# A change to a kernel

A Trainium2 kernel in raw Bass. Each change is traced through the code before it is run; then its result is given, and at the end why.

## The inputs

From the reference program:

~~~python
kernel_name = 'mk_gnn_preln_d4_gnn_r64_c71d2c'
~~~

The reference program's inputs, by name, type and shape:

~~~text
x: float32 [100000, 128]
src: int32 [50000]
dst: int32 [50000]
edge_attr_64: float32 [50000, 64]
edge_weight: float32 [50000]
L0_gnn_W1: float32 [320, 256]
L0_gnn_b1: float32 [256]
L0_gnn_W2: float32 [256, 128]
L0_gnn_b2: float32 [128]
L1_gnn_W: float32 [128, 128]
L1_gnn_b: float32 [128]
L2_gnn_W1: float32 [128, 512]
L2_gnn_b1: float32 [512]
L2_gnn_W2: float32 [512, 128]
L2_gnn_b2: float32 [128]
L3_gnn_W: float32 [128, 128]
L3_gnn_b: float32 [128]
~~~

## The kernel

This version passes the check below. Parts that the changes do not touch are left out, as marked.

~~~python
import concourse.bass as bass
from concourse import mybir
from contextlib import ExitStack
F32 = mybir.dt.float32
F32R = mybir.dt.float32r
I32 = mybir.dt.int32
ALU = mybir.AluOpType
ACT = mybir.ActivationFunctionType
AX = mybir.AxisListType
D = 128
N = 100000
E = 50000
NODE_TURNS = -(-N // 512)
NP = NODE_TURNS * 512
EDGE_TURNS = -(-E // 512)
EP = EDGE_TURNS * 512
DUMMY = NP
NR = NP + 512
# ... lines 19 to 24 left out
TILES = WINDOW // 128
BLOCKS = WINDOW // BLOCK
HALF = NODE_TURNS // 2
# ... lines 28 to 31 left out
class Turn:
    def __init__(self, i, const, stride=0):
        self.i, self.const, self.stride = i, const, stride
        self.n = const if i is None else i * stride + const
    def slot(self, d=2):
        assert self.stride % d == 0
        return self.const % d
    def use(self, d=2):
        return self.const // d if self.i is None else i_times(self.i, self.stride // d) + self.const // d
    def first(self):
        return self.i is None and self.const == 0
def i_times(i, k):
    return i if k == 1 else i * k
class Part:
    def __init__(self, count, lag, step):
        self.count, self.lag, self.step = count, lag, step
def run(eng, part, oldest=4):
    unroll = 4 if part.count == NODE_TURNS else 2
    first = part.lag + oldest
    first += (part.count - first) % unroll
    def turn(const, i=None):
        def at(k):
            if i is None and not 0 <= const - k < part.count:
                return None
            return Turn(i, const - k, 0 if i is None else unroll)
        part.step(at)
    for c in range(first):
        turn(c)
    with eng.Fori(0, (part.count - first) // unroll) as i:
        for u in range(unroll):
            turn(first + u, i)
    for c in range(part.count, part.count + part.lag):
        turn(c)
def wait_past(eng, sem, value):
    if not isinstance(value, int) or value > 0:
        eng.wait_ge(sem, value)
class Steps:
    def __init__(self, eng, sem, per_turn):
        self.eng, self.sem, self.per_turn, self.turn, self.done = eng, sem, per_turn, None, 0
    def begin(self, turn):
        self.turn, self.done = turn, 0
    def inc(self, instruction):
        self.done += 1
        instruction.then_inc(self.sem, 1)
# ... lines 76 to 79 left out
def build(nc, x, src, dst, ea, ew, m1_w1, m1_b1, m1_w2, m1_b2, l1_w, l1_b, g_w1, g_b1, g_w2, g_b2, l3_w, l3_b, out):
    ctx = ExitStack()
    def sb(name, shape, dt=F32):
        return ctx.enter_context(nc.sbuf_tensor(name, shape, dt))
    def sem(name):
        return ctx.enter_context(nc.semaphore(name))
    def dram(name, shape, dt=F32):
        return nc.dram_tensor(name, shape, dt, kind="Internal").ap()
    with ctx:
        src_pad = dram("src_pad", [EP])
        dst_pad = dram("dst_pad", [EP])
        blocks = dram("blocks", [EP // BLOCK + BLOCKS, 3, BLOCK])
        x1 = dram("x1", [NR, D])
# ... lines 93 to 95 left out
        s2 = dram("s2", [NR, D])
        z2 = dram("z2", [NP, D])
        t2 = dram("t2", [NR, D])
# ... lines 99 to 101 left out
        rank = sb("rank", [128, 4, 512])
# ... lines 103 to 119 left out
        ones = sb("ones", [128, 128])
# ... lines 121 to 136 left out
        win_w = sb("win_w", [128, NODE_TURNS, TILES])
        w1s, w1d = sb("w1s", [128, 256]), sb("w1d", [128, 256])
# ... lines 139 to 145 stand in the diff
        gw1 = sb("gw1", [128, 512])
        gb1 = sb("gb1", [128, 4])
        gw2 = sb("gw2", [128, 4, 128])
# ... lines 149 to 157 stand in the diff
        leader = sb("leader", [128, EP // 128], I32)
        dinv = sb("dinv", [128, 4 * NODE_TURNS])
        rows = sb("rows", [128, 2, 8, 128])
# ... lines 161 to 168 stand in the diff
        wgidx = sb("wgidx", [128, 4, TILES], I32)
        sidx = sb("sidx", [128, 2, 4], I32)
        eq = sb("eq", [128, 2, 4, 512])
        junk = sb("junk", [128, 4, 512])
# ... lines 173 to 178 left out
        off = sb("off", [128, 4])
        off2 = sb("off2", [128, 4])
# ... lines 181 to 187 stand in the diff
        nb = sb("nb", [128, 4, 4 * DW])
        nt = sb("nt", [128, 4, 512])
# ... lines 190 to 201 left out
        bank = [ctx.enter_context(nc.psum_tensor(f"bank{i}", [128, 512], F32)) for i in range(8)]
# ... lines 203 to 213 left out
        x1_set = sem("x1_set")
        dummies_set = sem("dummy_rows_set")
# ... lines 216 to 267 left out
        mlp, wag, gc1, gc2, gra = Edge("mlp", lead=True), Edge("wag", lead=True), Edge("gc1", norm=False), Edge("gc2", norm=False), Edge("gra")
# ... lines 269 to 280 left out
        w_gcn = Windowed(gc1, n_gcn, 1, 1, w_x2)
        w_x3 = Windowed(gc2, n_x3, 2, 1, w_gcn)
        w_out = Windowed(gra, n_out, 1, 1, w_x3)
        ea_loaded = [sem(f"ea_loaded{u}") for u in range(2)]
        turned = sem("mlp_turned")
        turned_out = sem("mlp_turned_out")
# ... lines 287 to 293 stand in the diff
        product = sem("window_product")
        out_product = sem("window_out_product")
# ... lines 296 to 317 left out
        ghid_dve = sem("gcn_hidden_dve")
        ea_flat = ea.rearrange("e f -> (e f)")
# ... lines 320 to 326 stand in the diff
            return t.rearrange("p (s f) -> p s f", s=4)
        def row4(t):
            return t[:, :].rearrange("p (a f) -> p a f", a=1).to_broadcast([128, 4, 128])
        def each4(t, n):
            return t[:, bass.ds(n * 4, 4)].rearrange("p (s a) -> p s a", a=1).to_broadcast([128, 4, 128])
# ... lines 332 to 350 left out
        def rows4(t):
            return rows[:, :, :, :].rearrange("p u (v s) f -> p (u v) s f", s=4)[:, t.slot(4), :, :]
# ... lines 353 to 360 left out
        def _(sp):
            w = LIST
            sp.wait_ge(pad_ready, 3)
            for j, (of, lo) in enumerate(((src, 0), (dst, 0), (dst, 1))):
                whole = (E - lo) // w
                sp.dma_start(list_i[0:whole, j, :], of[lo:lo + whole * w].rearrange("(a b) -> a b", b=w)).then_inc(lists_in, 16)
                sp.dma_start(list_i[whole:whole + 1, j, 0:E - lo - whole * w], of[lo + whole * w:E].rearrange("(a b) -> a b", a=1)).then_inc(lists_in, 16)
            sp.dma_start(list_w[0:E // w, :], ew[0:E // w * w].rearrange("(a b) -> a b", b=w)).then_inc(lists_in, 16)
            sp.dma_start(list_w[E // w:E // w + 1, 0:E % w], ew[E // w * w:E].rearrange("(a b) -> a b", a=1)).then_inc(lists_in, 16)
            consts = [(w1s[:, :], m1_w1[0:128, :]), (w1d[:, :], m1_w1[128:256, :]), (w1e[:, :], m1_w1[256:320, :]),
# ... lines 371 to 387 stand in the diff
            in_blocks = blocks[0:EP // BLOCK, :, :].rearrange("(a r) j b -> a r j b", a=112)
            for j, of in enumerate((list_f[:, 0, :], list_f[:, 1, :], list_w[:, :])):
# ... lines 390 to 401 left out
            for to, wd in ((x1, D), (d1, DW), (s2, D), (t2, D), (s3, D)):
                sp.dma_start(to[DUMMY:NR, :].rearrange("(p r) f -> p (r f)", r=4), zero[:, 0:4 * wd]).then_inc(dummies_set, 16)
            def load_idx_row(e, of, t):
# ... lines 405 to 413 stand in the diff
                    flat = ea_flat[t.n * 512 * 64:E * 64]
                    sp.dma_start(to[:, 0, :], flat[0:256 * 64].rearrange("(p j) -> p j", p=128)).then_inc(ea_loaded[t.slot()], 16)
                    sp.dma_start(to[0:rest, 1, :], flat[256 * 64:].rearrange("(p j) -> p j", p=rest)).then_inc(ea_loaded[t.slot()], 16)
# ... lines 417 to 424 stand in the diff
                    for to, of in ((d1, d1_row[:, :, :].rearrange("p r f -> p (r f)")), (s3, zero[:, :])):
                        sp.dma_start(to[bass.ds(at(0).n * 1024, 1024), :].rearrange("(p r) f -> p (r f)", r=8), of).then_inc(targets_set, 16)
                run(sp, Part(EDGE_TURNS, 0, step))
            def idx_rows(e):
                return Part(EDGE_TURNS, 0, lambda at: load_idx_row(e, dst_pad, at(0)))
            def row_slots_free(e):
                return lambda: sp.wait_ge(e.row_read, EDGE_TURNS)
            def node_io(flow, inputs_read, ins, outs, sums=None):
                def step(at):
                    new = at(0)
                    if new:
                        if sums and new.first():
                            sp.wait_ge(sums.scattered, 64 * EDGE_TURNS)
                        wait_past(sp, inputs_read, new.n - 3)
                        for of, buf in ins:
                            sp.dma_start(buf[:, new.slot(4), 0:4 * of.shape[1]], nodes(of, new.n)).then_inc(node_loaded[new.slot(4)], 16)
# ... lines 441 to 474 left out
        def _(pool):
# ... lines 476 to 486 left out
            G.memset(rank[:, :, :], 1.0).then_inc(ready, 1)
# ... lines 488 to 490 left out
            for s in range(4):
                place = dict(base=256 * (s // 2) + s % 2, pattern=[[-1, 512]], channel_multiplier=2)
                G.affine_select(out=rank[:, s, :], in_=rank[:, s, :], compare_op=ALU.is_ge, fill=LATER, **place).then_inc(ready, 1)
                pool.wait_ge(ready, 4 + 2 * s)
                G.affine_select(out=rank[:, s, :], in_=rank[:, s, :], compare_op=ALU.not_equal, fill=0.0, **place).then_inc(ready, 1)
            G.iota(dummy_i[:, :], [[128, 4]], base=DUMMY, channel_multiplier=1).then_inc(ready, 1)
            def gate(*waits):
# ... lines 498 to 525 stand in the diff
                for h, buf in enumerate((na, nt)):
                    to = buf[0:HALF, :, :].rearrange("g u f -> g (u f)")
                    for j in range(BLOCKS):
                        pool.indirect_dma_start(to[:, 3 * BLOCK * j:3 * BLOCK * (j + 1)], None,
                                                blocks[:, :, :].rearrange("a j b -> a (j b)"),
# ... lines 531 to 537 stand in the diff
                    for u in range(4):
                        gate((node_stored[u], flow.stores_done))
                return wait
            def gathers(w, of, rows_read):
                def step(at):
                    t = at(0)
                    gate((w.gidx_ready, t.n + 1), (rows_read, t.n - 3))
                    for s in range(TILES):
                        pool.indirect_dma_start(rows4(t)[:, s, :], None, of,
                                                bass.IndirectOffsetOnAxis(ap=wgidx[:, t.slot(4), s:s + 1], axis=0))\
# ... lines 548 to 554 stand in the diff
                (x1_whole, gathers(w_x2, x1, wag.xn_ready)),
                (whole(w_x2), gathers(w_gcn, h2, split_ready)),
                (whole(w_gcn), gathers(w_x3, z2, gc2.summed)),
                (whole(w_x3), gathers(w_out, x3, gra.xn_ready)),
# ... lines 559 to 565 left out
        def _(dve):
            V = nc.vector
            V.memset(bias_rows[:, :, :], 0.0).then_inc(bias_rows_zeroed, 1)
            V.memset(bias_split[:, :, :], 0.0).then_inc(bias_rows_zeroed, 1)
            V.memset(w_f[:, :], 0.0).then_inc(w_zeroed, 1)
            V.memset(src_f[:, EP // 128:], 0.0).then_inc(spare_set, 1)
            V.memset(dst_f[:, EP // 128:], 0.0).then_inc(spare_set, 1)
            V.memset(last_blocks[:, 2, :], 0.0).then_inc(spare_set, 1)
            V.memset(win_src[:, NODE_TURNS:, :], 0.0).then_inc(counted, 1)
            V.memset(ones[:, :], 1.0).then_inc(counted, 1)
# ... lines 576 to 657 left out
            def set_gidx(e, n, slot, tabs):
                for j, tab in enumerate(tabs):
                    ins = V.tensor_scalar(gidx[:, slot, 4 * j:4 * j + 4], cols(tab, n), float(N - 1), None, ALU.min)
                ins.then_inc(e.gidx_ready, 1)
            def set_next_gidx(e, new, tabs):
                wait_past(dve, e.gathered[1 - new.slot()], 64 * len(tabs) * (new.use() + new.slot()))
                set_gidx(e, new.n + 1, 1 - new.slot(), tabs)
            def row_stats(steps, count, rows_of, st, mean_var, between=None):
                for s in range(count):
                    steps.inc(V.bn_stats(st[:, s, :], rows_of(s)))
                steps.wait()
# ... lines 669 to 672 left out
            def scale_and_bias(e, steps, t, count):
                dve.wait_ge(e.sd_ready, t.n + 1)
                steps.inc(V.reciprocal(rstd[:, t.slot(), 0:count], sd[:, t.slot(), 0:count]))
# ... lines 676 to 693 stand in the diff
                steps.inc(V.scalar_tensor_tensor(out=off2[:, :], in0=cnt[:, :], scalar=LATER, in1=off[:, :], op0=ALU.is_ge, op1=ALU.mult))
                steps.wait()
                return V.tensor_tensor(sidx[:, t.slot(), :], off2[:, :], key[:, t.slot(), :], ALU.add)
            steps = Steps(dve, mlp.dve, 8 + 1)
# ... lines 698 to 707 stand in the diff
                elif t:
                    lead_key(t)
                if t:
# ... lines 711 to 732 stand in the diff
                    set_gidx(then, 0, 0, (src_f,))
                return prepare
            def wag_step(at):
                new, old = at(0), at(1)
                if new:
                    wsteps.begin(new)
                    set_next_gidx(wag, new, (src_f,))
# ... lines 740 to 746 stand in the diff
                    wlead.end()
                if new:
                    dve.wait_ge(wag.gathered[new.slot()], 64 * (new.use() + 1))
                    row_stats(wsteps, 4, lambda s: rows[:, new.slot(), s, :], stats, mv[:, new.slot(), :, :],
                              lambda: wsteps.inc(copy_cols(key[:, new.slot(), :], cols(dst_f, new.n)))).then_inc(wag.var_ready, 1)
                if old:
                    wait_past(dve, aggT_psum, old.n)
                    dve.wait_ge(wag.xn_ready, old.n + 1)
                    V.tensor_tensor(xw[:, 0, :, :], xn[:, 0:4, :], each4(w_f, old.n), ALU.mult).then_inc(xw_ready, 1)
                if new:
# ... lines 757 to 763 stand in the diff
            wlead = Steps(dve, wag.dve_lead, 6 + 1)
            xsteps = Steps(dve, n_x2.dve, 4)
            xsteps2 = Steps(dve, x2_norm_steps, 3)
            def x2_step(at):
                new, old = at(0), at(1)
                if new:
# ... lines 770 to 776 left out
                    row_stats(xsteps, 4, lambda k: nt[:, s4, 128 * k:128 * k + 128], nstats, nmv[:, s, :, :],
                              lambda: V.tensor_copy(degree[:, s, :], by4(nb[:, s4, :])[:, :, D])).then_inc(n_x2.inputs_read, 1)
# ... lines 779 to 781 left out
            def x2_scale(t):
# ... lines 783 to 791 left out
                V.scalar_tensor_tensor(out=nnmr[:, s, :], in0=nmv[:, s, :, 0], scalar=-1.0, in1=nrstd[:, s, :],
                                       op0=ALU.mult, op1=ALU.mult).then_inc(x2_norm, 1)
                xsteps2.end()
            def plain_edges(e, norm):
                psteps = Steps(dve, e.dve, 1 + (5 if norm else 0))
                def step(at):
                    t, old = at(0), at(1)
                    if old:
                        wait_past(dve, e.scattered, 64 * (old.n - 1))
                        copy_cols(sidx[:, old.slot(), :], cols(leader, old.n)).then_inc(e.sidx_ready, 1)
# ... lines 802 to 807 left out
                    if norm:
                        dve.wait_ge(e.gathered[t.slot()], 64 * (t.use() + 1))
                        row_stats(psteps, 4, lambda s: rows[:, t.slot(), s, :], stats, mv[:, t.slot(), :, :], keys).then_inc(e.var_ready, 1)
                    else:
                        keys()
# ... lines 813 to 819 stand in the diff
                    dve.sem_inc(e.row_read, 1)
                    psteps.end()
                return Part(EDGE_TURNS, 1, step)
# ... lines 823 to 834 left out
            def z2_out(flow, t):
# ... lines 836 to 838 left out
                V.tensor_tensor(by4(no[:, s4, :]), by4(bank[5][:, :]), each4(dinv, t.n), ALU.mult).then_inc(n_gcn.result, 1)
# ... lines 840 to 923 left out
            def plain_windows(w, node_first, node_last, lag, eq_lag=0):
                def step(at):
# ... lines 926 to 932 left out
            def w_gcn_first(at):
# ... lines 934 to 937 left out
                if at(1):
                    t = at(1)
# ... lines 940 to 948 stand in the diff
            gsteps = Steps(dve, gc1.dve, 1)
            def w_gcn_last(at):
                t = at(3)
                if t:
                    s4 = t.slot(4)
                    gsteps.begin(t)
                    dve.wait_ge(gc1.summed, t.n + 1)
# ... lines 956 to 958 left out
                    V.tensor_tensor(by4(nt[:, s4, :]), by4(ntmp[:, t.slot(), :]), each4(dinv, t.n), ALU.mult).then_inc(n_gcn.inputs_read, 1)
# ... lines 960 to 1013 left out
        def _(act):
            S = nc.scalar
            act.wait_ge(loads, 16 * n_const)
            act.wait_ge(tables, 64)
            act.dma_start(x1[0:N, :].rearrange("(a r) f -> a (r f)", a=800), x.rearrange("(a r) f -> a (r f)", a=800)).then_inc(x1_set, 16)
            act.wait_ge(zero_ready, 2)
            act.dma_start(x1[N:NP, :].rearrange("(p r) f -> p (r f)", r=4), zero[0:(NP - N) // 4, 0:4 * D]).then_inc(x1_set, 16)
            def root(e, t, count):
                act.wait_ge(e.var_ready, t.n + 1)
                S.activation(sd[:, t.slot(), 0:count], mv[:, t.slot(), 0:count, 1], ACT.Sqrt, bias=eps_c[:, :]).then_inc(e.sd_ready, 1)
            def normalise(e, t, count, func, to=xn, of=None):
                of = rows[:, t.slot(), :, :] if of is None else of
                act.wait_ge(e.norm_ready, t.n + 1)
                for s in range(count):
                    ins = S.activation(to[:, s, :], of[:, s, :], func, bias=nmr[:, t.slot(), s:s + 1],
                                       scale=rstd[:, t.slot(), s:s + 1])
                ins.then_inc(e.xn_ready, 1)
            def sums_out(e, t, of, to):
                act.wait_ge(e.summed, t.n + 1)
                wait_past(act, e.scattered, 64 * (t.n - 1))
                S.activation(to[:, t.slot(), :, 0:D], by4(of[:, :]), ACT.Copy).then_inc(e.out_ready, 1)
# ... lines 1035 to 1040 stand in the diff
                        S.activation(ehid[:, c, :], bank[3 + c][:, :], ACT.Relu, bias=b1c[:, c:c + 1]).then_inc(hid_out, 1)
                if at(1):
                    for j, (to, of, func) in enumerate(((hTs, bank[0], ACT.Relu), (hTd, bank[1], ACT.Relu), (eT, bank[2], ACT.Copy))):
# ... lines 1044 to 1054 stand in the diff
                if at(1):
                    act.wait_ge(aggT_psum, at(1).n + 1)
                    S.activation(hTs[:, :], bank[0][:, :], ACT.Copy).then_inc(aggT_out, 1)
# ... lines 1058 to 1067 left out
            def x2_roots(t):
# ... lines 1069 to 1071 left out
                S.activation(nsd[:, s, 4:8], degree[:, s, :], ACT.Sqrt, bias=1.0).then_inc(nsd_ready, 1)
# ... lines 1073 to 1156 left out
        def _(pe):
            T = nc.tensor
# ... lines 1159 to 1162 left out
            for h in range(2):
                for nxt in range(2):
                    lo = HALF * h + nxt
# ... lines 1166 to 1169 left out
            T.transpose(bank[7][0:1, 0:128], lag_col[:, :], ident[:, :]).then_inc(lag_psum, 1)
# ... lines 1171 to 1173 left out
            for h, buf in enumerate((nb, no)):
                of = window_lists(buf)
                for l in range(3):
                    for s in range(TILES):
                        if n >= 4:
                            pe.wait_ge(win_out, n - 3)
                        T.transpose(bank[n % 4][:, 0:HALF], of[:, WINDOW * l + 128 * s:WINDOW * l + 128 * s + 128], ident[0:HALF, 0:HALF]).then_inc(win_psum, 1)
                        n += 1
            def turn_rows(to, of):
# ... lines 1183 to 1199 stand in the diff
                    for c in range(2):
                        f = slice(128 * c, 128 * c + 128)
                        T.matmul(bank[3 + c][:, :], w1s[:, f], hTs[:, :], start=True, stop=False)
                        T.matmul(bank[3 + c][:, :], w1d[:, f], hTd[:, :], start=False, stop=False)
                        T.matmul(bank[3 + c][:, :], w1e[:, f], eT[:, :], start=False, stop=True).then_inc(hid_psum, 1)
                if t1:
                    pe.wait_ge(ea_loaded[t1.slot()], 16 * (t1.use() + (2 if last_turn(t1) else 1)))
                    pe.wait_ge(mlp.xn_ready, t1.n + 1)
                    wait_past(pe, turned_out, 3 * t1.n)
                    turn_rows(bank[0], lambda s: xn[:, s, :]).then_inc(turned, 1)
                    turn_rows(bank[1], lambda s: xn[:, 4 + s, :]).then_inc(turned, 1)
# ... lines 1211 to 1230 stand in the diff
                    pe.wait_ge(xw_ready, t.n + 1)
                    pe.wait_ge(wag.eq_ready, t.n + 1)
                    wait_past(pe, aggT_out, t.n)
                    for s in range(4):
                        ins = T.matmul(bank[0][:, :], xw[:, 0, s, :], eq[:, t.slot(), s, :], start=(s == 0), stop=(s == 3))
                    ins.then_inc(aggT_psum, 1)
                    pe.wait_ge(aggT_out, t.n + 1)
                    wait_past(pe, wag.out_ready, t.n)
# ... lines 1239 to 1241 left out
                    ins.then_inc(wag.summed, 1)
            def plain_sums(e):
                def step(at):
                    t = at(0)
                    if t:
# ... lines 1247 to 1253 stand in the diff
                if new:
                    pe.wait_ge(n_gcn.inputs_read, new.n + 1)
# ... lines 1256 to 1271 left out
            def hidden(t, of):
                for c in range(4):
                    T.matmul(bank[1 + c][:, :], gw1[:, 128 * c:128 * c + 128], of, start=True, stop=True).then_inc(ghid_psum, 1)
            def gra_step(at):
                t = at(0)
                if t:
# ... lines 1278 to 1284 stand in the diff
                    pe.wait_ge(node_loaded[new.slot(4)], n_out.loaded(new))
                    wait_past(pe, n_out.turned_out, new.n)
# ... lines 1287 to 1300 left out
            def sumsT(w, t, of):
                wait_past(pe, w.sums_out, t.n - 1)
# ... lines 1303 to 1305 left out
            def w_x2_step(at):
                t = at(2)
                if t:
                    pe.wait_ge(wag.eq_ready, t.n + 1)
                    pe.wait_ge(xw_ready, t.n + 1)
                    sumsT(w_x2, t, xw[:, t.slot(), :, :])
                    for q in range(4):
                        for s in range(TILES):
                            ins = T.matmul(bank[4 + t.slot(4)][:, 2 * q:2 * q + 2], eq[:, t.slot(), s, 128 * q:128 * q + 128].bitcast(F32R), ones[:, 0:2].bitcast(F32R),
                                           start=(s == 0), stop=(s == TILES - 1))
                    ins.then_inc(w_x2.summed, 1)
                if at(3):
# ... lines 1318 to 1331 stand in the diff
                    T.matmul(bank[6 + t.slot()][:, f], ident[:, :], na[:, t.slot(4), f], start=True, stop=False)
                    for s in range(TILES):
                        ins = T.matmul(bank[6 + t.slot()][:, f], eq[:, t.slot(), s, f], rows4(t)[:, s, :], start=False, stop=(s == TILES - 1))
                return ins
            def w_gcn_step(at):
# ... lines 1337 to 1340 left out
                if at(2):
                    t = at(2)
# ... lines 1343 to 1349 stand in the diff
                    wait_past(pe, n_gcn.turned_out, t.n)
                    turn_rows(bank[0], lambda s: nt[:, t.slot(4), 128 * s:128 * s + 128]).then_inc(n_gcn.turned, 1)
                if at(5):
                    second_product(at(5))
            def w_x3_step(at):
                if at(1):
                    t = at(1)
                    pe.wait_ge(gc2.eq_ready, t.n + 1)
                    pe.wait_ge(w_x3.gathered[t.slot(4)], 16 * TILES * (t.use(4) + 1))
                    pe.wait_ge(node_loaded[t.slot(4)], w_x3.loaded(t))
                    wait_past(pe, gc2.out_ready, t.n - 1)
                    own_and_sums(t).then_inc(gc2.summed, 1)
            def w_out_step(at):
                t = at(2)
                if t:
                    pe.wait_ge(gra.eq_ready, t.n + 1)
                    pe.wait_ge(gra.xn_ready, t.n + 1)
                    sumsT(w_out, t, xn2(t)).then_inc(gra.summed, 1)
                if at(3):
                    pe.wait_ge(w_out.sums_out, at(3).n + 1)
# ... lines 1370 to 1403 left out
~~~

## The check

Each version is built for the chip and then run in the instruction-level simulator with its race detector on. The run must end, and the outputs must be finite and agree with the reference within bounds. A version can fail by a data race, a semaphore race, a deadlock, NaN or inf, wrong values, a read of memory that it has not written, or a refusal by the build. The simulator fills memory that was never written with NaN and refuses most reads of bytes that still belong to an earlier tile.

## Change 1, to the kernel above

~~~diff
--- before.py
+++ after.py
@@ -139,7 +139,6 @@
         w1e = sb("w1e", [64, 256])
         b1c = sb("b1c", [128, 2])
         w2c = sb("w2c", [128, 2, 128])
-        b2r = sb("b2r", [128, 128])
         l1w = sb("l1w", [128, 128])
         l1wT = sb("l1wT", [128, 128])
         l1b = sb("l1b", [128, 128])
@@ -149,9 +148,9 @@
         gb2 = sb("gb2", [128, 128])
         l3w = sb("l3w", [128, 128])
         l3b = sb("l3b", [128, 128])
-        bias_rows = sb("bias_rows", [128, 2, 128])
-        bias_high = sb("bias_high", [128, 2, 128])
-        bias_split = sb("bias_split", [128, 2, 128])
+        bias_rows = sb("bias_rows", [128, 3, 128])
+        bias_high = sb("bias_high", [128, 3, 128])
+        bias_split = sb("bias_split", [128, 3, 128])
         src_f = sb("src_f", [128, EP // 128 + 4])
         dst_f = sb("dst_f", [128, EP // 128 + 4])
         w_f = sb("w_f", [128, EP // 128])
@@ -161,8 +160,8 @@
         xn = sb("xn", [128, 8, 128])
         xw = sb("xw", [128, 2, 4, 128])
         eav = sb("eav", [128, 2, 4, 64])
-        high = sb("high", [128, 2, TILES, 128])
-        low = sb("low", [128, 2, TILES, 128])
+        high = sb("high", [128, 2, 4, 128])
+        low = sb("low", [128, 2, 4, 128])
         idx_row = sb("idx_row", [128, 2, 512])
         key = sb("key", [128, 2, 4])
         gidx = sb("gidx", [128, 2, 8], I32)
@@ -181,7 +180,6 @@
         hTs, hTd = sb("hTs", [128, 512]), sb("hTd", [128, 512])
         eT = sb("eT", [64, 512])
         ehid = sb("ehid", [128, 2, 512])
-        msg = sb("msg", [128, 4, 128])
         mout = sb("mout", [128, 2, 4, 128])
         dout = sb("dout", [128, 2, 4, DW])
         na = sb("na", [128, 4, 512])
@@ -287,7 +285,8 @@
         hid_psum = sem("mlp_hidden")
         hid_out = sem("mlp_hidden_out")
         msg_psum = sem("mlp_messages")
-        msg_out = sem("mlp_messages_out")
+        msg_high = sem("mlp_messages_high")
+        msg_split = sem("mlp_messages_split")
         split_steps = sem("gcn_split_steps")
         split_ready = sem("gcn_rows_split")
         gra_scale_steps = sem("gra_scale_steps")
@@ -320,7 +319,7 @@
         last_rows = N - (NODE_TURNS - 1) * 512
         full = (E // 256) * 256
         rest = (E - full) // 2
-        n_const = 18
+        n_const = 19
         def nodes(a, n, count=512):
             return a[bass.ds(n * 512, count), :].rearrange("(p k) f -> p (k f)", k=4)
         def by4(t):
@@ -371,17 +370,17 @@
                       (w2c[:, :, :], m1_w2.rearrange("(c p) n -> p c n", p=128)), (l1w[:, :], l1_w), (gw1[:, :], g_w1),
                       (gw2[:, :, :], g_w2.rearrange("(c p) n -> p c n", p=128)), (l3w[:, :], l3_w)]
             consts += [(to[:, :], of.rearrange("(a n) -> a n", a=1).to_broadcast([128, 128]))
-                       for to, of in ((b2r, m1_b2), (l1b, l1_b), (gb2, g_b2), (l3b, l3_b))]
+                       for to, of in ((l1b, l1_b), (gb2, g_b2), (l3b, l3_b))]
             for to, of in consts:
                 sp.dma_start(to, of).then_inc(loads, 16)
             with nc.allow_non_contiguous_dma(reason="bias vectors as columns, once"):
                 sp.dma_start(b1c[:, :], m1_b1.rearrange("(c p) -> p c", p=128)).then_inc(loads, 16)
                 sp.dma_start(gb1[:, :], g_b1.rearrange("(c p) -> p c", p=128)).then_inc(loads, 16)
             sp.wait_ge(bias_rows_zeroed, 2)
-            for j, of in enumerate((l1_b, l3_b)):
+            for j, of in enumerate((l1_b, l3_b, m1_b2)):
                 for p in (0, 32):
                     sp.dma_start(bias_rows[p:p + 1, j, :], of.rearrange("(a n) -> a n", a=1)).then_inc(loads, 16)
-            assert len(consts) + 6 == n_const
+            assert len(consts) + 8 == n_const
             sp.wait_ge(lists_float, 1)
             for j, to in enumerate((src_pad, dst_pad)):
                 sp.dma_start(to.rearrange("(a b) -> a b", b=w), list_f[:, j, :]).then_inc(lists_out, 16)
@@ -405,9 +404,7 @@
                 wait_past(sp, e.row_read, t.n - 1)
                 sp.dma_start(idx_row[:, t.slot(), :], of[bass.ds(t.n * 512, 512)].rearrange("(a n) -> a n", a=1).to_broadcast([128, 512]))\
                     .then_inc(e.row_loaded[t.slot()], 16)
-            def mlp_loads(at):
-                t = at(0)
-                load_idx_row(mlp, src_pad, t)
+            def load_attributes(t):
                 wait_past(sp, turned, 3 * (t.n - 1))
                 to = eav[:, t.slot(), :, :].rearrange("p (b k) f -> p b (k f)", k=2)
                 if last_turn(t):
@@ -417,8 +414,14 @@
                 else:
                     of = ea_flat[bass.ds(t.n * (512 * 64), 512 * 64)]
                     sp.dma_start(to, of.rearrange("(b p j) -> p b j", b=2, p=128)).then_inc(ea_loaded[t.slot()], 16)
-            run(sp, Part(EDGE_TURNS - 1, 0, mlp_loads))
-            mlp_loads(lambda k: Turn(None, EDGE_TURNS - 1))
+            def mlp_loads(at):
+                if at(0):
+                    load_attributes(at(0))
+                if at(1):
+                    load_idx_row(mlp, src_pad, at(1))
+            run(sp, Part(EDGE_TURNS - 1, 1, mlp_loads))
+            load_attributes(Turn(None, EDGE_TURNS - 1))
+            load_idx_row(mlp, src_pad, Turn(None, EDGE_TURNS - 1))
             def set_targets():
                 sp.wait_ge(d1_row_ready, 1)
                 def step(at):
@@ -498,28 +501,25 @@
                 for s, v in waits:
                     wait_past(pool, s, v)
                 pool.sem_inc(gates, 1)
-            def edge_step(e, of, tiles, rows_read, to, buf, lag, batches, target_set):
+            def edge_step(e, of, tiles, rows_read, to, buf, lag, target_set):
                 def step(at):
                     new, old = at(0), at(lag)
-                    for b in range(batches):
-                        if new:
-                            if b == 0:
-                                gate((e.gidx_ready, new.n + 1), (rows_read, new.n - 1))
-                            for s in range(b * tiles // batches, (b + 1) * tiles // batches):
-                                pool.indirect_dma_start(rows[:, new.slot(), s, :], None, of,
-                                                        bass.IndirectOffsetOnAxis(ap=gidx[:, new.slot(), s:s + 1], axis=0))\
-                                    .then_inc(e.gathered[new.slot()], 16)
-                        if old:
-                            if b == 0:
-                                gate((e.out_ready, old.n + 1), (e.sidx_ready, old.n + 1))
-                            if b == 0 and old.first():
-                                for s, v in target_set:
-                                    gate((s, v))
-                            else:
-                                gate((e.scattered, 64 * old.n + 64 // batches * b))
-                            for s in range(b * 4 // batches, (b + 1) * 4 // batches):
-                                pool.indirect_dma_start(to, bass.IndirectOffsetOnAxis(ap=sidx[:, old.slot(), s:s + 1], axis=0),
-                                                        buf[:, old.slot(), s, :], None, compute_op=ALU.add).then_inc(e.scattered, 16)
+                    if new:
+                        gate((e.gidx_ready, new.n + 1), (rows_read, new.n - 1))
+                        for s in range(tiles):
+                            pool.indirect_dma_start(rows[:, new.slot(), s, :], None, of,
+                                                    bass.IndirectOffsetOnAxis(ap=gidx[:, new.slot(), s:s + 1], axis=0))\
+                                .then_inc(e.gathered[new.slot()], 16)
+                    if old:
+                        gate((e.out_ready, old.n + 1), (e.sidx_ready, old.n + 1))
+                        if old.first():
+                            for s, v in target_set:
+                                gate((s, v))
+                        else:
+                            gate((e.scattered, 64 * old.n))
+                        for s in range(4):
+                            pool.indirect_dma_start(to, bass.IndirectOffsetOnAxis(ap=sidx[:, old.slot(), s:s + 1], axis=0),
+                                                    buf[:, old.slot(), s, :], None, compute_op=ALU.add).then_inc(e.scattered, 16)
                 return step, lag
             def gather_window_blocks():
                 gate((blocks_out, 64), (window_block_set, 2))
@@ -531,7 +531,7 @@
                                                 bass.IndirectOffsetOnAxis(ap=window_block[:, h, j:j + 1], axis=0))\
                             .then_inc(blocks_in, 16)
             gather_window_blocks()
-            step, lag = edge_step(mlp, x, 8, mlp.xn_ready, x1, mout, 5, 2, [(x1_set, 32), (dummies_set, 80)])
+            step, lag = edge_step(mlp, x, 8, mlp.xn_ready, x1, mout, 5, [(x1_set, 32), (dummies_set, 80)])
             run(pool, Part(EDGE_TURNS, lag, step))
             def whole(flow):
                 def wait():
@@ -548,7 +548,7 @@
                             .then_inc(w.gathered[t.slot(4)], 16)
                 return Part(NODE_TURNS, 0, step)
             def batches(e, of, rows_read, to, buf, target_set):
-                step, lag = edge_step(e, of, 4, rows_read, to, buf, 3, 1, target_set)
+                step, lag = edge_step(e, of, 4, rows_read, to, buf, 3, target_set)
                 return Part(EDGE_TURNS, lag, step)
             x1_whole = lambda: gate((mlp.scattered, 64 * EDGE_TURNS))
             passes(pool, nothing, [
@@ -676,18 +676,16 @@
                 steps.wait()
                 V.scalar_tensor_tensor(out=nmr[:, t.slot(), 0:count], in0=mv[:, t.slot(), 0:count, 0], scalar=-1.0,
                                        in1=rstd[:, t.slot(), 0:count], op0=ALU.mult, op1=ALU.mult).then_inc(e.norm_ready, 1)
-            def equalities(t, batch):
+            def equalities(t):
                 for s in range(4):
-                    lo = 256 * (s // 2) if batch == 256 else 0
-                    ins = V.tensor_scalar(eq[:, t.slot(), s, 0:batch].bitcast(F32R).rearrange("q (b k p) -> q b k p", k=2, p=128),
-                                          idx_row[:, t.slot(), lo:lo + batch].rearrange("q (b p k) -> q b k p", k=2, p=128),
+                    ins = V.tensor_scalar(eq[:, t.slot(), s, :].bitcast(F32R).rearrange("q (b k p) -> q b k p", k=2, p=128),
+                                          idx_row[:, t.slot(), :].rearrange("q (b p k) -> q b k p", k=2, p=128),
                                           key[:, t.slot(), s:s + 1], None, ALU.is_equal)
                 return ins
-            def leaders(steps, t, batch):
+            def leaders(steps, t):
                 for s in range(4):
-                    lo = 256 * (s // 2) if batch == 256 else 0
-                    steps.inc(V.scalar_tensor_tensor(out=junk[:, s, 0:batch], in0=idx_row[:, t.slot(), lo:lo + batch],
-                                                     scalar=key[:, t.slot(), s:s + 1], in1=rank[:, s, lo:lo + batch],
+                    steps.inc(V.scalar_tensor_tensor(out=junk[:, s, :], in0=idx_row[:, t.slot(), :],
+                                                     scalar=key[:, t.slot(), s:s + 1], in1=rank[:, s, :],
                                                      op0=ALU.is_equal, op1=ALU.mult, accum_out=cnt[:, s:s + 1]))
                 steps.inc(V.tensor_tensor(off[:, :], dummy_f[:, :], key[:, t.slot(), :], ALU.subtract))
                 steps.wait()
@@ -698,10 +696,15 @@
             lead = Steps(dve, mlp.dve_lead, 1 + 6)
             set_gidx(mlp, 0, 0, (src_f, dst_f))
             def mlp_step(at):
-                new, t = at(0), at(2)
+                new, t = at(0), at(3)
+                if new:
+                    set_next_gidx(mlp, new, (src_f, dst_f))
+                if t:
+                    dve.wait_ge(msg_high, t.n + 1)
+                    V.tensor_tensor(low[:, t.slot(), :, :].bitcast(F32R), by4(bank[5][:, :]), high[:, t.slot(), :, :], ALU.subtract)\
+                        .then_inc(msg_split, 1)
                 if new:
                     steps.begin(new)
-                    set_next_gidx(mlp, new, (src_f, dst_f))
                     dve.wait_ge(mlp.gathered[new.slot()], 128 * (new.use() + 1))
                     row_stats(steps, 8, lambda s: rows[:, new.slot(), s, :], stats, mv[:, new.slot(), :, :],
                               lambda: t and lead_key(t)).then_inc(mlp.var_ready, 1)
@@ -711,22 +714,20 @@
                     dve.wait_ge(mlp.row_loaded[t.slot()], 16 * (t.use() + 1))
                     wait_past(dve, mlp.summed, t.n - 1)
                     lead.wait()
-                    equalities(t, 256).then_inc(mlp.eq_ready, 1)
+                    equalities(t).then_inc(mlp.eq_ready, 1)
                 if new:
                     scale_and_bias(mlp, steps, new, 8)
                     steps.end()
                 if t:
                     wait_past(dve, mlp.scattered, 64 * (t.n - 1))
-                    leaders(lead, t, 256).then_inc(mlp.sidx_ready, 1)
+                    leaders(lead, t).then_inc(mlp.sidx_ready, 1)
                     dve.wait_ge(mlp.sidx_ready, t.n + 1)
                     dve.sem_inc(mlp.row_read, 1)
                     lead.end()
-                    dve.wait_ge(msg_psum, t.n + 1)
-                    V.tensor_tensor(msg[:, :, :], by4(bank[5][:, :]), row4(b2r), ALU.add).then_inc(msg_out, 1)
             def lead_key(t):
                 lead.begin(t)
                 lead.inc(copy_cols(key[:, t.slot(), :], cols(src_f, t.n)))
-            run(dve, Part(EDGE_TURNS, 2, mlp_step))
+            run(dve, Part(EDGE_TURNS, 3, mlp_step))
             def sums_landed(e, then):
                 def prepare():
                     dve.wait_ge(e.scattered, 64 * EDGE_TURNS)
@@ -740,7 +741,7 @@
                 if old:
                     wlead.begin(old)
                     wait_past(dve, wag.scattered, 64 * (old.n - 1))
-                    leaders(wlead, old, 512).then_inc(wag.sidx_ready, 1)
+                    leaders(wlead, old).then_inc(wag.sidx_ready, 1)
                     wlead.inc(V.tensor_scalar(dout[:, old.slot(), :, D], cnt[:, :], 1.0, None, ALU.add))
                     dve.wait_ge(wag.sidx_ready, old.n + 1)
                     copy_cols(cols(leader, old.n), sidx[:, old.slot(), :]).then_inc(wag.row_read, 1)
@@ -757,7 +758,7 @@
                     dve.wait_ge(wag.row_loaded[new.slot()], 16 * (new.use() + 1))
                     wait_past(dve, wag.summed, new.n - 1)
                     wsteps.wait()
-                    equalities(new, 512).then_inc(wag.eq_ready, 1)
+                    equalities(new).then_inc(wag.eq_ready, 1)
                     scale_and_bias(wag, wsteps, new, 4)
                     wsteps.end()
             wsteps = Steps(dve, wag.dve, 4 + 1 + 1)
@@ -813,7 +814,7 @@
                     dve.wait_ge(e.row_loaded[t.slot()], 16 * (t.use() + 1))
                     wait_past(dve, e.summed, t.n - 1)
                     psteps.wait()
-                    equalities(t, 512).then_inc(e.eq_ready, 1)
+                    equalities(t).then_inc(e.eq_ready, 1)
                     if norm:
                         scale_and_bias(e, psteps, t, 4)
                     dve.wait_ge(e.eq_ready, t.n + 1)
@@ -940,9 +941,9 @@
                     split.begin(t)
                     dve.wait_ge(w_gcn.gathered[t.slot(4)], 16 * TILES * (t.use(4) + 1))
                     wait_past(dve, gc1.summed, t.n - 1)
-                    split.inc(V.tensor_scalar(high[:, t.slot(), :, :].bitcast(F32R), rows4(t)[:, 0:TILES, :], 1.0, None, ALU.mult))
+                    split.inc(V.tensor_scalar(high[:, t.slot(), 0:TILES, :].bitcast(F32R), rows4(t)[:, 0:TILES, :], 1.0, None, ALU.mult))
                     split.wait()
-                    V.tensor_tensor(low[:, t.slot(), :, :].bitcast(F32R), rows4(t)[:, 0:TILES, :], high[:, t.slot(), :, :], ALU.subtract)\
+                    V.tensor_tensor(low[:, t.slot(), 0:TILES, :].bitcast(F32R), rows4(t)[:, 0:TILES, :], high[:, t.slot(), 0:TILES, :], ALU.subtract)\
                         .then_inc(split_ready, 1)
                     split.end()
             split = Steps(dve, split_steps, 1)
@@ -1035,6 +1036,10 @@
             def mlp_step(at):
                 if at(0):
                     root(mlp, at(0), 8)
+                if at(3):
+                    act.wait_ge(msg_psum, at(3).n + 1)
+                    wait_past(act, mlp.summed, at(3).n - 1)
+                    S.activation(high[:, at(3).slot(), :, :].bitcast(F32R), by4(bank[5][:, :]), ACT.Copy).then_inc(msg_high, 1)
                 if at(2):
                     for c in range(2):
                         act.wait_ge(hid_psum, 2 * at(2).n + c + 1)
@@ -1044,11 +1049,11 @@
                         act.wait_ge(turned, 3 * at(1).n + j + 1)
                         p = 64 if j == 2 else 128
                         S.activation(to[:, :], of[0:p, :], func).then_inc(turned_out, 1)
-                if at(3):
-                    sums_out(mlp, at(3), bank[6], mout)
+                if at(4):
+                    sums_out(mlp, at(4), bank[6], mout)
                 if at(0):
                     normalise(mlp, at(0), 8, ACT.Identity)
-            run(act, Part(EDGE_TURNS, 3, mlp_step))
+            run(act, Part(EDGE_TURNS, 4, mlp_step))
             def wag_step(at):
                 if at(0):
                     root(wag, at(0), 4)
@@ -1183,17 +1188,22 @@
                 for s in range(4):
                     ins = T.transpose(to[:, 128 * s:128 * s + 128], of(s), ident[:, :])
                 return ins
-            def batch_sums(to, of, slot, batch):
-                per = batch // 128
+            def batch_sums(to, of, slot):
                 for s2 in range(4):
-                    c = s2 % per
-                    for k in range(per):
-                        s = s2 - c + k
-                        ins = T.matmul(to[:, 128 * s2:128 * s2 + 128], eq[:, slot, s, 128 * c:128 * c + 128],
-                                       of(s), start=(k == 0), stop=(k == per - 1))
+                    f = slice(128 * s2, 128 * s2 + 128)
+                    for s in range(4):
+                        ins = T.matmul(to[:, f], eq[:, slot, s, f], of(s), start=(s == 0), stop=(s == 3))
+                return ins
+            def split_sums(to, t, tiles):
+                for q in range(4):
+                    f = slice(128 * q, 128 * q + 128)
+                    for s in range(tiles):
+                        for part in (low, high):
+                            ins = T.matmul(to[:, f], eq[:, t.slot(), s, f].bitcast(F32R), part[:, t.slot(), s, :].bitcast(F32R),
+                                           start=(s == 0 and part is low), stop=(s == tiles - 1 and part is high))
                 return ins
             def mlp_step(at):
-                t1, t2, t3 = at(1), at(2), at(3)
+                t1, t2, t4 = at(1), at(2), at(4)
                 if t2:
                     pe.wait_ge(turned_out, 3 * t2.n + 3)
                     wait_past(pe, hid_out, 2 * t2.n)
@@ -1211,20 +1221,21 @@
                     for s in range(4):
                         ins = T.transpose(bank[2][0:64, 128 * s:128 * s + 128], eav[:, t1.slot(), s, :], ident[:, :])
                     ins.then_inc(turned, 1)
-                if t3:
-                    pe.wait_ge(msg_out, t3.n + 1)
-                    pe.wait_ge(mlp.eq_ready, t3.n + 1)
-                    wait_past(pe, mlp.out_ready, t3.n)
-                    batch_sums(bank[6], lambda s: msg[:, s, :], t3.slot(), 256).then_inc(mlp.summed, 1)
+                if t4:
+                    pe.wait_ge(msg_split, t4.n + 1)
+                    pe.wait_ge(mlp.eq_ready, t4.n + 1)
+                    wait_past(pe, mlp.out_ready, t4.n)
+                    split_sums(bank[6], t4, 4).then_inc(mlp.summed, 1)
                 if t2:
                     pe.wait_ge(hid_out, 2 * t2.n + 2)
-                    wait_past(pe, msg_out, t2.n)
+                    wait_past(pe, msg_split, t2.n)
                     for s in range(4):
                         f = slice(128 * s, 128 * s + 128)
                         for c in range(2):
-                            ins = T.matmul(bank[5][:, f], ehid[:, c, f], w2c[:, c, :], start=(c == 0), stop=(c == 1))
+                            T.matmul(bank[5][:, f], ehid[:, c, f], w2c[:, c, :], start=(c == 0), stop=False)
+                        ins = T.matmul(bank[5][:, f], ones[:, :].bitcast(F32R), bias_split[:, 2, :].bitcast(F32R), start=False, stop=True)
                     ins.then_inc(msg_psum, 1)
-            run(pe, Part(EDGE_TURNS, 3, mlp_step))
+            run(pe, Part(EDGE_TURNS, 4, mlp_step))
             def wag_step(at):
                 t = at(0)
                 if t:
@@ -1247,7 +1258,7 @@
                         pe.wait_ge(e.gathered[t.slot()], 64 * (t.use() + 1))
                         pe.wait_ge(e.eq_ready, t.n + 1)
                         wait_past(pe, e.out_ready, t.n - 1)
-                        batch_sums(bank[6 + t.slot()], lambda s: rows[:, t.slot(), s, :], t.slot(), 512).then_inc(e.summed, 1)
+                        batch_sums(bank[6 + t.slot()], lambda s: rows[:, t.slot(), s, :], t.slot()).then_inc(e.summed, 1)
                 return step
             def gcn_step(at):
                 new, old = at(0), at(1)
@@ -1278,7 +1289,7 @@
                     pe.wait_ge(gra.xn_ready, t.n + 1)
                     pe.wait_ge(gra.eq_ready, t.n + 1)
                     wait_past(pe, gra.out_ready, t.n)
-                    batch_sums(bank[6], lambda s: xn[:, s, :], t.slot(), 512).then_inc(gra.summed, 1)
+                    batch_sums(bank[6], lambda s: xn[:, s, :], t.slot()).then_inc(gra.summed, 1)
             def out_step(at):
                 new, old = at(0), at(1)
                 if new:
@@ -1318,14 +1329,6 @@
                     pe.wait_ge(w_x2.sums_out, at(3).n + 1)
                     wait_past(pe, n_x2.inputs_read, at(3).n - 1)
                     product_of(at(3), l1wT, 0, product)
-            def split_sums(t):
-                for q in range(4):
-                    f = slice(128 * q, 128 * q + 128)
-                    for s in range(TILES):
-                        for part in (low, high):
-                            ins = T.matmul(bank[6 + t.slot()][:, f], eq[:, t.slot(), s, f].bitcast(F32R), part[:, t.slot(), s, :].bitcast(F32R),
-                                           start=(s == 0 and part is low), stop=(s == TILES - 1 and part is high))
-                return ins
             def own_and_sums(t):
                 for q in range(4):
                     f = slice(128 * q, 128 * q + 128)
@@ -1343,7 +1346,7 @@
                     pe.wait_ge(gc1.eq_ready, t.n + 1)
                     pe.wait_ge(split_ready, t.n + 1)
                     wait_past(pe, n_gcn.inputs_read, t.n - 1)
-                    split_sums(t).then_inc(gc1.summed, 1)
+                    split_sums(bank[6 + t.slot()], t, TILES).then_inc(gc1.summed, 1)
                 if at(4):
                     t = at(4)
                     pe.wait_ge(n_gcn.inputs_read, t.n + 1)
~~~

### Trace

1. Hunks in order.
- Buffers: `b2r` and `msg` go. `bias_rows`, `bias_high`, `bias_split` grow to 3 rows per partition. `high`, `low` become `[128, 2, 4, 128]`.
- Semaphores: `msg_out` becomes `msg_high` and `msg_split`; `n_const` becomes 19.
- SP: `m1_b2` joins the bias rows; `mlp_loads` issues attributes one turn ahead of the index row.
- Pool: `edge_step` loses its batches; each turn has 8 gathers, then 4 scatters.
- DVE: `equalities` and `leaders` always span 512; mlp lag goes 2 to 3; `low` is computed from bank 5 and `high`. The w_gcn split slices `0:TILES`.
- ACT: `high` is copied from bank 5 at lag 3; `sums_out` moves to lag 4.
- PE: sums at lag 4 through `split_sums` (bank 6, F32R); bias enters bank 5 by a `ones` matmul; helper signatures change.

2. Load count. `consts` holds w1s, w1d, w1e, w2c, l1w, gw1, gw2, l3w (8) plus 3 broadcasts = 11. The loop adds 3×2 = 6 DMAs and b1c, gb1 add 2, so 11 + 8 = 19. The assert and `16 * n_const` agree.

3. Who writes `bias_split[:, 2, :]`? The memset covers `[:, :, :]`, and rows 0 and 32 of `bias_rows` are loaded for j = 0, 1, 2. The high/low computation stands in left-out lines that the diff does not touch, so whether it spans the whole tile and which wait PE has on it cannot be read. The zero memset at least excludes unwritten bytes. Summing 128 partitions against `ones` gives the split bias in every output row, with shape [128,128] into slice `f` of bank 5.

4. Bank 5 group. Per slice s: c=0 starts, c=1 continues, the bias matmul stops. `start` clears the bits of the whole bank, but earlier slices are already complete and are not added to again. Data is kept, so the four slices stand. The PSUM page of the Trainium skill states exactly that only bits are cleared.

5. DVE loop, step c, with t = c-3. For c = 0..2 `t` is None and the lambda does nothing. At c = 3, DVE waits `msg_high` ≥ 1. ACT step 3 gives it after `msg_psum` ≥ 1, which PE step 2 (t2 = 0) gives. PE step 2 needs `hid_out` ≥ 2 from ACT step 2 and no split, as `wait_past(pe, msg_split, 0)` is skipped. No cycle at the start.

6. Middle trip c = 20.
- PE: hidden for 18 needs `turned_out` 57 from ACT step 19. Turning 19 needs `xn_ready` 20 from ACT step 19. Sums of 16 need `msg_split` 17 and `eq_ready` 17, both DVE step 19, and `out_ready` 16 (turn 15, ACT step 19).
- PE message matmul of 18 needs `msg_split` 18: DVE step 20, placed before its gather wait.
- That DVE line needs `msg_high` 18: ACT step 20, which needs `msg_psum` 18 from PE step 19, and `summed` 16 (turn 15) from PE step 19.
- ACT then needs `hid_psum` 38 from PE step 20's first block, the turns, and `summed` 17 from PE step 20's sums of 16. `normalise` needs DVE `norm_ready` 21, behind equalities of 17, which wait `summed` 16. Every arrow goes back in time, so no loop closes.

7. Is `low` overwritten too early? DVE prints no `summed` wait before it. Slot t%2 was read by the sums of t-2, whose end is `summed` t-1. ACT executes `wait_past(act, mlp.summed, at(3).n - 1)` before `msg_high`, and DVE waits on `msg_high`; the order is transitive. The `high` write is covered by the same wait, and DVE's read of `high[t-2]` precedes `msg_split` t-1, which PE awaited.

8. Bank 5 readers: ACT reads, then DVE reads after `msg_high`, then PE rewrites after `msg_split` ≥ t2.n. ACT and DVE are never in the bank together, nor PE with either. `tensor_tensor` takes one PSUM input only, which is legal.

9. `eq` slot: PE reads turn c-4 at step c; DVE rewrites that slot for c-2 at step c+1 after `summed` ≥ c-3. `ehid`: ACT step c rewrites it after `msg_psum` of turn c-3, whose matmuls were the readers.

10. Pool step c = 20, lag 5: gather needs `gidx_ready` 21 (DVE step 19) and `xn_ready` 19 (ACT step 18). Scatter of 15 needs `out_ready` 16, from ACT step 19, whose sums precede its `normalise`. `sidx_ready` 16 comes from DVE step 18. DVE step 19 rewrites sidx for 16 after `scattered` ≥ 960 = 64·15, meaning turn 14, issued in Pool step 19. `mout` is guarded likewise.

11. Does one batch of 512 still scatter unique rows? Four scatter-adds now run unordered within a turn. `rank` has full 512 columns per s, and `leaders` multiplies it over all of `idx_row`; any earlier equal edge pushes `cnt` to LATER and the row to its own `dummy_f` entry. Leaders are therefore unique in the 512. Between turns `gate((e.scattered, 64 * old.n))` waits. The first turn takes the target gates.

12. Sum tiles: eq for all four s against each q of 128 columns, `start` at (s=0, low), `stop` at (s=3, high). All keys of the 512 now meet, matching step 11.

13. SP order. `Part(97, 1)`: first = 5, and (97-5) is even, so 46 trips of two cover 5..96. Tail c = 97 loads row 96, then attributes 97, row 97. Could attributes starve behind a row wait? Attributes t+2 follow row t, which needs `row_read` t-1, from turn t-2 in DVE step t+1. PE first needs attributes t+2 at step t+3. DVE step t+1 depends on PE steps up to t+1 only, so the order holds, 96 and 97 included.

14. Unroll elsewhere: DVE lag 3 gives first 7, raised to 8; PE and ACT first 8; Pool 9 raised to 10. All leave even remainders from 98, and slots follow const%2.

15. Steps counters: lead 1 + 4 + 1 + 1 = 7 matches `1 + 6`. `set_next_gidx` ahead of `steps.begin` does not use the counter.

16. Operands: ACT writing F32R from PSUM to SBUF is an SBUF write; the Trainium skill states no bar. DVE then forms the remainder from the stored `high`, so low + high restores the message. `rows4(t)[:, s]` with four tiles caps TILES at 4, so `0:TILES` fits.

17. Space: `b2r` and `msg` free 2560 bytes per partition; biases add 1536; `high`/`low` add 2048·(4-TILES). The total is not printed, so it cannot be formed.

18. Weighing: no fault was met. The riskiest new access is DVE's `low` write without its own `summed` wait, closed by ACT's `wait_past(act, mlp.summed, at(3).n - 1)` behind `msg_high`. Residual risk lies in the unseen bias split and the space total. The forecast is a pass.

Verdict before the run: it passes the check (chance of passing: 80 in 100).

### Result

The version deadlocked.

~~~text
DeadlockException: Deadlock detected!
simulate(): machine quiescent with 29 timeline(s) still parked — deadlock:
  core 0 I-10714: parked on SemWait { wait: SyncWait { sync_type: semaphore, id: 224, ant_name: Some("mlp_hidden_out"), wait_mode: sem_ge_imm, wait_value: Some(4), wait_reg: None }, receive_overhead_ns: 12 }
  core 0 I-110: parked on SemWait { wait: SyncWait { sync_type: semaphore, id: 135, ant_name: Some("mlp_idx_row_read"), wait_mode: sem_ge_imm, wait_value: Some(1), wait_reg: None }, receive_overhead_ns: 0 }
  core 0 I-1857: parked on SemWait { wait: SyncWait { sync_type: semaphore, id: 130, ant_name: Some("mlp_gidx_ready"), wait_mode: sem_ge_imm, wait_value: Some(6), wait_reg: None }, receive_overhead_ns: 8 }
  core 0 I-4448: parked on SemWait { wait: SyncWait { sync_type: semaphore, id: 226, ant_name: Some("mlp_messages_high"), wait_mode: sem_ge_imm, wait_value: Some(1), wait_reg: None }, receive_overhead_ns: 7 }
[cut]
~~~

## Trying a fix

DVE is parked on `mlp_messages_high` ≥ 1, the first wait of turn 0's `low` in its step 3. That line now stands before `row_stats`, which gives `var_ready` 4. ACT step 3 calls `root(mlp, at(0), 8)` first and waits for that `var_ready` 4; its copy to `high`, which gives `msg_high` 1, stands behind it. So each waits for the other. The rest follows: PE step 3 wants `mlp_hidden_out` 4 from ACT's Relus of turn 1, Pool step 5 wants `mlp_gidx_ready` 6 from DVE step 4, and SP wants `mlp_idx_row_read` 1 from the end of DVE step 3. The message is cut, so ACT's own line is not seen. The two engines need one order. Moving `root` behind the copy keeps the change's early `low`; moving `low` would give that up.

~~~diff
--- before.py
+++ after.py
@@ -1035,10 +1035,10 @@
                 S.activation(to[:, t.slot(), :, 0:D], by4(of[:, :]), ACT.Copy).then_inc(e.out_ready, 1)
             def mlp_step(at):
-                if at(0):
-                    root(mlp, at(0), 8)
                 if at(3):
                     act.wait_ge(msg_psum, at(3).n + 1)
                     wait_past(act, mlp.summed, at(3).n - 1)
                     S.activation(high[:, at(3).slot(), :, :].bitcast(F32R), by4(bank[5][:, :]), ACT.Copy).then_inc(msg_high, 1)
+                if at(0):
+                    root(mlp, at(0), 8)
                 if at(2):
                     for c in range(2):
~~~

In step c the copy needs `msg_psum` c - 2 and `summed` c - 4, both from PE step c - 1, and that step needs only DVE and ACT steps up to c - 1. DVE then forms `low`, gives `var_ready` c + 1, and `root` follows. No buffer, count or space changes. The left-out bias split and its ordering before PE's read were never exercised to the end, nor were the later passes, so some risk stays; a pass is likely. Chance of passing: 85 in 100.

The patched version passed the check.

The pass confirms the crossing and cures it; the copy and `low` keep their places. It gives up `root` running ahead of the message copy; moving `low` below `row_stats` would also serve. It was not run on a chip. The forecast's "that step needs only DVE and ACT steps" leaves out SP's `ea_loaded`. PE parked in step 3 had also passed step 2's `bias_split` read, so that read was already exercised.

## Why change 1 failed

The rule: where two engines run in order, neither may wait for an instruction that the other has queued behind a wait for a signal that the first gives only after its own wait. The Trainium skill's PSUM page calls the ScalarE and VectorE queues strict FIFO; its page on hangs lists unsatisfiable waits. Before the change DVE's message wait closed its step and went to PE, behind everything that `root` needed. A chip would likely hang too.

The trace in hindsight. Step 5 went wrong: "ACT step 3 gives it after `msg_psum` ≥ 1" skips the first line of ACT's step, `root(mlp, at(0), 8)`. Step 6 repeats it: it lists `norm_ready` 21 for `normalise` but not `root`'s `var_ready` 21, and concludes that "Every arrow goes back in time". At c = 20, DVE wants `msg_high` 18 before giving `var_ready` 21, and ACT wants the reverse: both arrows stay inside step 20.

The assumption was that ACT reaches its lag-3 block at the start of the step. The waits of both engines in printed order would have shown the crossing at c = 3, the first turn in which `at(0)` and `at(3)` both exist.

Step 18 looked for the risk in the wrong place. Step 7's ordering argument is sound, but in change 1 the order it relies on is reached only once ACT gets past `root`; in the patched version it stands ahead of `root`.

Step 11 names the wrong edge. The `affine_select` with `ALU.is_ge` fills `LATER` where the column lies past the edge's own place, so a later equal edge, not an earlier one, sends a row to `dummy_f`; one leader per key still follows.

To carry over. When a software-pipelined step gains a wait on another engine, placed before a signal that the other engine needs, list both engines' waits and increments in code order for the first step in which the blocks concerned all run, and look for a pair that cross within the same step.
